# A change to a kernel

A Trainium2 kernel in raw Bass. Each change is traced through the code before it is run; then its result is given, and at the end why.

## The inputs

From the reference program:

~~~python
kernel_name = 'mk_conv_seq_d2_conv_nchw512_r4_e050a8'
~~~

The reference program's inputs, by name, type and shape:

~~~text
x: float32 [2, 128, 32, 32]
L0_conv_bn1_g: float32 [128]
L0_conv_bn1_b: float32 [128]
L0_conv_bn2_g: float32 [128]
L0_conv_bn2_b: float32 [128]
L0_conv_qw: float32 [8, 16, 16]
L0_conv_kw: float32 [8, 16, 16]
L0_conv_vw: float32 [8, 16, 16]
L0_conv_out_w: float32 [128, 128]
L0_conv_out_b: float32 [128]
L0_conv_off_dw_w: float32 [16, 1, 6, 6]
L0_conv_off_dw_b: float32 [16]
L0_conv_off_pw_w: float32 [2, 16]
L0_conv_cpb_w1: float32 [2, 32]
L0_conv_cpb_b1: float32 [32]
L0_conv_cpb_w2: float32 [32, 32]
L0_conv_cpb_b2: float32 [32]
L0_conv_cpb_w3: float32 [32, 1]
L0_conv_cpb_b3: float32 [1]
L0_conv_mlp_w1: float32 [512, 128]
L0_conv_mlp_b1: float32 [512]
L0_conv_mlp_w2: float32 [128, 512]
L0_conv_mlp_b2: float32 [128]
L1_conv_bn1_g: float32 [128]
L1_conv_bn1_b: float32 [128]
L1_conv_bn2_g: float32 [128]
L1_conv_bn2_b: float32 [128]
L1_conv_qw: float32 [8, 16, 16]
L1_conv_kw: float32 [8, 16, 16]
L1_conv_vw: float32 [8, 16, 16]
L1_conv_out_w: float32 [128, 128]
L1_conv_out_b: float32 [128]
L1_conv_off_dw_w: float32 [16, 1, 6, 6]
L1_conv_off_dw_b: float32 [16]
L1_conv_off_pw_w: float32 [2, 16]
L1_conv_cpb_w1: float32 [2, 32]
L1_conv_cpb_b1: float32 [32]
L1_conv_cpb_w2: float32 [32, 32]
L1_conv_cpb_b2: float32 [32]
L1_conv_cpb_w3: float32 [32, 1]
L1_conv_cpb_b3: float32 [1]
L1_conv_mlp_w1: float32 [512, 128]
L1_conv_mlp_b1: float32 [512]
L1_conv_mlp_w2: float32 [128, 512]
L1_conv_mlp_b2: float32 [128]
~~~

## The kernel

This version passes the check below. Parts that the changes do not touch are left out, as marked.

~~~python
from contextlib import ExitStack
import numpy as np
import concourse.bass as bass
from concourse import mybir
F32 = mybir.dt.float32
F32R = mybir.dt.float32r
BF16 = mybir.dt.bfloat16
ALU = mybir.AluOpType
ACT = mybir.ActivationFunctionType
AX_X = mybir.AxisListType.X
LAYERS, B, C, H, W = 2, 2, 128, 32, 32
G, DH = 8, 16
HW = H * W
KS, DF = 6, 4
HD = WD = 8
NKV = HD * WD
# ... lines 17 to 20 left out
PAD = H + 2
SEGS = LAYERS * B
PAIRS = G // 2
UNITS = SEGS * PAIRS
ROWS = CT = 4
STRIDES = 8
PHASES = 2 * UNITS
UNIT_STEPS = 2 * STRIDES
SEG_STEPS = PAIRS * UNIT_STEPS
ALL_STEPS = SEGS * SEG_STEPS
# ... lines 31 to 36 stand in the diff
FY_ROWS = len(PRODUCTS) * CT
BIAS_ROWS = (FY_ROWS, FY_ROWS + 1, FY_ROWS + 2)
VEC = ["bn1_g", "bn1_b", "bn2_g", "bn2_b", "out_b", "mlp_b2", "dw_b", "w1x", "w1y", "b1", "b3"]
COLS, _at = {}, 0
for _name, _n in ([(v, 1) for v in VEC] + [("mlp_b1", 4), ("dw_w", KS * KS), ("pw", 2 * 2 * PAIRS), ("qw", 128)]
                  + [("kw", 128), ("vw", 128), ("out_w", 128), ("w2", 128), ("b2_row", 128), ("w3", STRIDES * 32),
# ... lines 43 to 54 left out
BEFORE_SLOTS = {
# ... lines 56 to 59 left out
    ("act", "offset_tanh", 0): 34, ("dve", "positions", 0): 37, ("pe", "spread", 0): 36,
    ("act", "features", 0): 36, ("act", "spread_out", 0): 37, ("dve", "features_sign", 0): 39,
    ("act", "distances", 0): 38, ("act", "distances", 1): 39, ("act", "distances", 2): 40,
    ("act", "distances", 3): 41, ("dve", "hats", 0): 42, ("dve", "hats", 1): 44,
    ("pool", "hat_products", 0): 42, ("pool", "hat_products", 1): 44, ("dve", "hat_products", 0): 45,
    ("dve", "hat_products", 1): 46, ("pe", "sample", 0): 47, ("dve", "sample_out", 0): 49,
# ... lines 66 to 87 stand in the diff
    for (engine, stage, part) in list(BEFORE_SLOTS) + list(AFTER_SLOTS):
        parts[engine, stage] = max(parts.get((engine, stage), 0), part + 1)
    def put(engine, step, stage, n):
        at[engine].setdefault(step, []).append((stage, n))
# ... lines 92 to 105 stand in the diff
    for unit in range(1, UNITS):
        put("dve", UNIT_STEPS * (unit - 1) + TERMS_SLOT, "hidden_terms", unit)
    for seg in range(1, SEGS):
        for (engine, stage, part), step in BEFORE_SLOTS.items():
            put(engine, SEG_STEPS * (seg - 1) + step, stage, parts[engine, stage] * seg + part)
# ... lines 111 to 119 stand in the diff
        if step < ALL_STEPS:
            order += [("z", 2 * step), ("z", 2 * step + 1)]
        order += [(s, n) for s, n in PLAN["pe"].get(step, []) if s in RING_STAGES]
    place, filled, emptied = {}, [0] * RING, [0] * RING
    for k, (stage, n) in enumerate(order):
        pair = k % RING
        before = emptied[pair]
# ... lines 127 to 130 left out
PLACE = ring()
def build(nc, x_in, consts, weights, x_out, features_dram, fy_dram, reciprocals_dram):
    with ExitStack() as ctx:
        def sb(name, shape, dt=F32):
            return ctx.enter_context(nc.sbuf_tensor(name, shape, dt))
        def ps(name, n):
            return ctx.enter_context(nc.psum_tensor(name, [128, n], F32))
        def sem(name):
            return ctx.enter_context(nc.semaphore(name))
# ... lines 140 to 142 left out
        scale = sb("scale", [128, LAYERS, 2])
        work = sb("work", [128, HW])
        xn = xn2 = attended = work
        qpad = [sb(f"qpad{p}", [128, PAD, PAD]) for p in range(2)]
# ... lines 147 to 155 left out
        fy_part = [sb(f"fy_part{s}", [128, PAIRS, W], BF16) for s in range(3)]
        fy_rest = sb("fy_rest", [128, PAIRS, W])
        hat_x = sb("hat_x", [128, 512])
        big = sb("big", [128, MLP_PARTS * HW])
        mlp_h = big[:].rearrange("p (c n) -> p c n", n=HW)
        hat_y = big[:].rearrange("p (k n) -> p k n", k=CHUNKS)
# ... lines 162 to 168 stand in the diff
        values = [sb(f"values{p}", [128, C]) for p in range(2)]
        hx = [sb(f"hx{p}", [128, CT, STRIDES, W]) for p in range(2)]
        hy = [sb(f"hy{p}", [128, CT, STRIDES, H]) for p in range(2)]
        fy = [sb(f"fy{p}", [128, STRIDES, H], BF16) for p in range(2)]
        h1 = [sb(f"h1_{k}", [128, CT, HALF]) for k in range(H1_BUFS)]
        h2 = [sb(f"h2_{k}", [128, ROWS, HALF]) for k in range(H2_BUFS)]
# ... lines 175 to 182 left out
        scores = [ps(f"scores{k}", HALF) for k in range(2)]
        const_loaded = sem("const_loaded")
        x_loaded = [sem(f"x_loaded{b}") for b in range(B)]
        early_loaded = [sem(f"early_loaded{l}") for l in range(LAYERS)]
        late_loaded = [sem(f"late_loaded{l}") for l in range(LAYERS)]
# ... lines 188 to 199 left out
        fy_stored = sem("fy_stored")
# ... lines 201 to 203 left out
        distances_ready = sem("distances_ready")
        feat_loaded = [sem(f"feat_loaded{p}") for p in range(2)]
        fy_loaded = [sem(f"fy_loaded{p}") for p in range(2)]
        terms_ready = sem("terms_ready")
        w1y_ready = sem("w1y_ready")
        u_ready = sem("u_ready")
        pair_filled = [sem(f"pair_filled{k}") for k in range(RING)]
# ... lines 211 to 216 stand in the diff
        sums_packed = sem("sums_packed")
        reciprocal_ready = sem("reciprocal_ready")
        reciprocals_stored = sem("reciprocals_stored")
        reciprocals_spread = sem("reciprocals_spread")
        attended_ready = sem("attended_ready")
        x1_ready = sem("x1_ready")
        xn2_ready = sem("xn2_ready")
        out_stored = sem("out_stored")
        dve_order = sem("dve_order")
        act_order = sem("act_order")
        def w(l, name):
            a, b = COLS[name]
            return wts[l][:, a:b]
        def cst(name):
            a, b = CONST[name]
            return const[:, a:b]
        def bank(h):
            return slice(HALF * h, HALF * (h + 1))
        def pair_of(stage, n):
            return pairs[PLACE[stage, n][0]]
        def wait_filled(engine, stage, n):
            pair, filled, _, _ = PLACE[stage, n]
            engine.wait_ge(pair_filled[pair], filled)
        def wait_emptied(engine, stage, n):
            pair, _, _, emptied = PLACE[stage, n]
            engine.wait_ge(pair_emptied[pair], emptied)
        def conv_product(engine, seg, oy):
            q = qpad[seg % 2][:]
            taps = w(seg // B, "dw_w").rearrange("p (a k) -> p a k", a=1).broadcast_to([128, WD, KS * KS])\
                .rearrange("p o (a b) -> p o a b", a=KS)
            window = bass.AP(tensor=q.tensor, offset=q.offset + DF * oy * PAD,
                             ap=[q.ap[0], [DF, WD], [PAD, KS], [1, KS]])
            out = conv_prod[:, WD * oy:WD * (oy + 1)].rearrange("p o (a b) -> p o a b", a=KS)
            return engine.tensor_tensor(out, window, taps, ALU.mult)
# ... lines 251 to 280 stand in the diff
                if unit >= 2:
                    sp.wait_ge(h1_ready, UNIT_STEPS * (unit - 1))
                for xy, dst in ((0, hx[p]), (1, hy[p])):
                    f = features_dram[seg, xy, pair]
                    for r in range(ROWS):
                        src = bass.AP(tensor=f.tensor, offset=f.offset + CT * STRIDES * r * W,
                                      ap=[[0, HID], [1, CT * STRIDES * W]])
                        sp.dma_start(dst[HID * r:HID * (r + 1)].rearrange("p c t q -> p (c t q)"), src)\
# ... lines 289 to 302 stand in the diff
            sp.dma_start(wts[0][:, EARLY:], weights[0][:, EARLY:]).then_inc(late_loaded[0], 16)
            sp.dma_start(x[1][:], x_in[1]).then_inc(x_loaded[1], 16)
            sp.dma_start(wts[1][:, 0:EARLY], weights[1][:, 0:EARLY]).then_inc(early_loaded[1], 16)
            sp.dma_start(wts[1][:, EARLY:], weights[1][:, EARLY:]).then_inc(late_loaded[1], 16)
            for unit in range(UNITS):
                seg, pair = unit // PAIRS, unit % PAIRS
                if pair == 0:
                    store_features(seg)
                    load_features(unit)
                    store_fy(seg)
                else:
# ... lines 314 to 325 stand in the diff
                seg, part = n // 2, n % 2
                wait_emptied(pool, "q", seg)
                if seg:
                    pool.wait_ge(conv_ready, 2 * seg)
                for oy in (2 * part, 2 * part + 1):
                    conv_product(pool, seg, oy).then_inc(conv_multiplied[0], 1)
            def hat_products(n):
                seg, part = n // 2, n % 2
                pool.wait_ge(hats_ready, 2 * seg + 1)
                for k in (2 * part, 2 * part + 1):
                    pool.tensor_tensor(bilinear[:, k], hat_y[:, k], hat_x[:], ALU.mult).then_inc(bilinear_ready[0], 1)
            stages = {"conv_products": conv_products, "hat_products": hat_products}
            for p in range(2):
                pool.memset(qpad[p][:], 0.0).then_inc(borders_zeroed, 1)
            for p in range(2):
                pool.memset(fy[p][:], 1.0).then_inc(ones_set, 1)
# ... lines 342 to 347 left out
        def _(act):
            def relu2(g, j):
                wait_filled(act, "z", 2 * g + j)
                if g >= H2_BUFS:
                    act.wait_ge(bias_added, g - H2_BUFS + 1)
                emptied("z", 2 * g + j, act.activation(h2[g % H2_BUFS][:, 2 * j:2 * (j + 1)].rearrange("p r n -> p (r n)"),
                                                       pair_of("z", 2 * g + j)[:], ACT.Relu))
            def copy_scores(phase):
# ... lines 356 to 363 stand in the diff
                ordered.n += 1
                ins.then_inc(act_order, 1)
                act.wait_ge(act_order, ordered.n)
            ordered.n = 0
            def emptied(stage, n, ins):
                ins.then_inc(pair_emptied[PLACE[stage, n][0]], 1)
# ... lines 370 to 379 left out
            def conv_gelu(seg):
                act.wait_ge(conv_ready, 2 * (seg + 1))
                act.activation(conv_act[:], conv[:], ACT.Gelu, bias=w(seg // B, "dw_b")).then_inc(gelu_ready, 1)
            def offset_tanh(seg):
                wait_filled(act, "offset", seg)
                emptied("offset", seg, act.activation(tanh[:].rearrange("p c u -> p (c u)"),
                                                      pair_of("offset", seg)[:, 0:2 * PAIRS], ACT.Tanh))
            def features(seg):
# ... lines 388 to 393 left out
                act.activation(pos_log[:], pos_abs[:], ACT.Ln, bias=1.0).then_inc(logs_ready, 1)
            def spread_out(seg):
                wait_filled(act, "spread", seg)
                here = pair_of("spread", seg)
                emptied("spread", seg, act.activation(hat_x[:], here[:, bank(0)], ACT.Abs, bias=cst("neg_x")))
                emptied("spread", seg, act.activation(key_y, here[:, bank(1)], ACT.Copy))
            def distances(n):
# ... lines 401 to 412 stand in the diff
                for u in range(PAIRS):
                    rows = slice(32 * u, 32 * (u + 1))
                    emptied("keys_values", seg, act.activation(keys_t[seg % 2][rows, u], here[rows, 0:128], ACT.Copy,
                                                               scale=DH ** -0.5))
                emptied("keys_values", seg, act.activation(values[seg % 2][:], here[:, HALF:HALF + C], ACT.Copy))
            def exp(phase):
                unit, h = phase // 2, phase % 2
                act.wait_ge(max_taken_off, phase + 1)
# ... lines 421 to 446 stand in the diff
                if g and g % STRIDES == 0 and g <= ALL_STEPS:
                    copy_scores(g // STRIDES - 1)
                for name, n in PLAN["act"].get(g, []):
                    stages[name](n)
        @block.vector
        def _(dve):
            def ordered(ins):
                ordered.n += 1
                ins.then_inc(dve_order, 1)
                dve.wait_ge(dve_order, ordered.n)
            ordered.n = 0
            def emptied(stage, n, ins):
                ins.then_inc(pair_emptied[PLACE[stage, n][0]], 1)
            def first_layer(g):
                unit, h, t = g // UNIT_STEPS, g // STRIDES % 2, g % STRIDES
                if g >= H1_BUFS:
                    wait_filled(dve, "z", 2 * (g - H1_BUFS) + 1)
                if g % UNIT_STEPS == 0:
                    dve.wait_ge(terms_ready, 2 * (unit + 1))
                ys = slice(H // 2 * h, H // 2 * (h + 1))
                dve.tensor_tensor(h1[g % H1_BUFS][:].rearrange("p c (y x) -> p c y x", x=W),
                                  hx[unit % 2][:, :, t].unsqueeze(2).broadcast_to([128, CT, H // 2, W]),
                                  hy[unit % 2][:, :, t, ys].unsqueeze(3).broadcast_to([128, CT, H // 2, W]), ALU.max)\
                    .then_inc(h1_ready, 1)
            def norm1(seg):
                l, b = seg // B, seg % B
# ... lines 473 to 479 stand in the diff
                    .then_inc(xn_ready, 1)
            def conv_products(n):
                seg, part = n // 2, n % 2
                wait_emptied(dve, "q", seg)
                for oy in (HD // 2 + 2 * part, HD // 2 + 2 * part + 1):
                    conv_product(dve, seg, oy).then_inc(conv_multiplied[1], 1)
            def conv_sum(n):
                seg, part = n // 2, n % 2
                dve.wait_ge(conv_multiplied[part], HD // 2 * (seg + 1))
# ... lines 489 to 491 left out
                dve.tensor_reduce(conv[:, s], conv_prod[:, s], AX_X, ALU.add).then_inc(conv_ready, 1)
            def positions(seg):
                wait_emptied(dve, "offset", seg)
                if seg >= 1:
                    wait_filled(dve, "spread", seg - 1)
# ... lines 497 to 504 left out
                dve.tensor_tensor(pos[:], cst("gridq").unsqueeze(1).broadcast_to([128, 2 * PAIRS, W]),
                                  coord[:, 2].unsqueeze(2).broadcast_to([128, 2 * PAIRS, W]), ALU.subtract)\
                    .then_inc(pos_ready, 1)
            def features_sign(seg):
                dve.wait_ge(logs_ready, 2 * (seg + 1))
# ... lines 510 to 516 stand in the diff
                ordered(dve.tensor_tensor(fy_rest[:], y, fy_part[0][:], ALU.subtract))
                dve.tensor_copy(fy_part[1][:], fy_rest[:]).then_inc(fy_ready, 1)
                dve.wait_ge(fy_ready, 3 * seg + 2)
                dve.tensor_tensor(fy_part[2][:], fy_rest[:], fy_part[1][:], ALU.subtract).then_inc(fy_ready, 1)
            def w1y_rows(l):
                dve.wait_ge(late_loaded[l], 16)
                if l:
                    wait_filled(dve, "u_rows", l - 1)
                dve.tensor_scalar(w1y_of_key[:], cst("own_key"), w(l, "w1y"), None, ALU.mult).then_inc(w1y_ready, 1)
            def fy_weights(l):
                wait_filled(dve, "u_rows", l)
                ins = dve.scalar_tensor_tensor(out=u_full[:], in0=w(l, "b2_row"), scalar=cst("is_bias"),
# ... lines 529 to 535 left out
                ordered(dve.tensor_scalar(u_full[:], u_part[0][:], cst("part")[:, 0:1], None, ALU.mult))
                ordered(dve.scalar_tensor_tensor(out=u_rest[:], in0=u_part[1][:], scalar=cst("part")[:, 1:2], in1=u_full[:],
                                                 op0=ALU.mult, op1=ALU.add))
                dve.scalar_tensor_tensor(out=u_rows[l][:], in0=u_part[2][:], scalar=cst("part")[:, 2:3], in1=u_rest[:],
                                         op0=ALU.mult, op1=ALU.add).then_inc(u_ready, 1)
                if l == 0:
                    w1y_rows(1)
            def hats(n):
                dve.wait_ge(distances_ready, CHUNKS // 2 * (n + 1))
# ... lines 545 to 549 left out
            def hat_products(n):
                seg, part = n // 2, n % 2
                dve.wait_ge(hats_ready, 2 * seg + 2)
                for k in (CHUNKS // 2 + 2 * part, CHUNKS // 2 + 2 * part + 1):
                    dve.tensor_tensor(bilinear[:, k], hat_y[:, k], hat_x[:], ALU.mult).then_inc(bilinear_ready[1], 1)
            def sample_out(seg):
                wait_filled(dve, "sample", seg)
                if seg >= 1:
                    wait_filled(dve, "keys_values", seg - 1)
                emptied("sample", seg, dve.tensor_tensor(
                    sampled[:], pair_of("sample", seg)[:, 0:128].rearrange("p (h k) -> p h k", h=2),
                    cst("own").unsqueeze(2).broadcast_to([128, 2, NKV]), ALU.mult))
            def hidden_terms(unit):
                l, p = unit // PAIRS // B, unit % 2
                dve.wait_ge(feat_loaded[p], 16 * 2 * ROWS * (unit // 2 + 1))
                dve.tensor_scalar(hx[p][:], hx[p][:], w(l, "w1x"), w(l, "b1"), ALU.mult, ALU.add).then_inc(terms_ready, 1)
                dve.tensor_scalar(hy[p][:], hy[p][:], w(l, "w1y"), -1.0, ALU.mult, ALU.mult).then_inc(terms_ready, 1)
            def score_max(phase):
                wait_filled(dve, "scores_t", phase)
                if phase >= 2:
                    dve.wait_ge(max_taken_off, phase - 1)
# ... lines 571 to 599 stand in the diff
                for k, name in ((0, "bn1_g"), (1, "bn2_g")):
# ... lines 601 to 607 stand in the diff
            ordered(dve.memset(keys_t[0][:], 0.0))
# ... lines 609 to 615 stand in the diff
            for g in range(LAST_STEP + 1):
                if g < ALL_STEPS:
                    first_layer(g)
                for name, n in PLAN["dve"].get(g, []):
                    stages[name](n)
        @block.tensor
        def _(pe):
            def layer2(g):
# ... lines 624 to 630 stand in the diff
                for r in range(ROWS):
                    if r % 2 == 0:
                        turn("z", 2 * g + r // 2)
                    y = fy[unit % 2][key[r], t, H // 2 * h:H // 2 * (h + 1)]
                    for c in range(CT):
# ... lines 636 to 638 left out
                for r in range(ROWS):
                    for c in range(CT):
                        ins = pe.matmul(z[r][32 * c:32 * (c + 1)], w(l, "w2")[key[r], key[r]], h1[g % H1_BUFS][key[r], c],
                                        start=False, stop=True)
                    if r % 2:
                        filled("z", 2 * g + r // 2, ins)
# ... lines 645 to 667 stand in the diff
                    pe.wait_ge(pair_emptied[pair], before)
            def filled(stage, n, ins):
                ins.then_inc(pair_filled[PLACE[stage, n][0]], 1)
            def u_of_layer(l):
                pe.wait_ge(late_loaded[l], 16)
# ... lines 673 to 675 left out
            def q(seg):
                pe.wait_ge(xn_ready, seg + 1)
                turn("q", seg)
                for h in range(2):
                    ins = pe.matmul(pair_of("q", seg)[:, bank(h)], w(seg // B, "qw"), xn[:, bank(h)], start=True, stop=True)
                filled("q", seg, ins)
            def image_transpose(seg):
                turn("image_t", seg)
                for k in range(CHUNKS):
                    s = slice(128 * k, 128 * (k + 1))
                    ins = pe.transpose(pair_of("image_t", seg)[:, s], xn[:, s], cst("ident"))
                filled("image_t", seg, ins)
            def offset(seg):
# ... lines 689 to 691 left out
                for h in range(2):
                    ins = pe.matmul(pair_of("offset", seg)[NKV * h:NKV * (h + 1), 0:2 * PAIRS], conv_act[:], pw[:, h],
# ... lines 694 to 702 left out
            def sample(seg):
# ... lines 704 to 707 left out
                for k in range(CHUNKS):
                    for u in range(PAIRS):
                        ins = pe.matmul(pair_of("sample", seg)[32 * u:32 * (u + 1), 0:128],
# ... lines 711 to 713 left out
            def keys_values(seg):
                wait_emptied(pe, "sample", seg)
                turn("keys_values", seg)
                s = sampled[:].rearrange("p h k -> p (h k)")
                here = pair_of("keys_values", seg)
                pe.matmul(here[:, 0:128], w(seg // B, "kw"), s, start=True, stop=True)
                filled("keys_values", seg, pe.matmul(here[:, HALF:HALF + C], s, w(seg // B, "vw"), start=True, stop=True))
            def scores_transpose(phase):
                unit, h = phase // 2, phase % 2
                pe.wait_ge(scores_copied, phase + 1)
                turn("scores_t", phase)
                for k in range(CHUNKS // 2):
                    s = slice(128 * k, 128 * (k + 1))
                    ins = pe.transpose(pair_of("scores_t", phase)[:, s], probs[:, unit % PAIRS, bank(h)][:, s], cst("ident"))
                filled("scores_t", phase, ins)
            def max_off(phase):
                wait_emptied(pe, "scores_t", phase)
                for k in range(CHUNKS // 2):
                    for n in range(2):
                        ins = pe.matmul(scores[phase % 2][NKV * n:NKV * (n + 1), 128 * k:128 * (k + 1)],
# ... lines 734 to 778 stand in the diff
                stages[name](n)
            pe.wait_ge(setup_done, 1)
            for g in range(LAST_STEP + 1):
                if g == SEG_STEPS // 2:
                    pe.wait_ge(early_loaded[1], 16)
                    pe.wait_ge(late_loaded[1], 16)
# ... lines 785 to 793 stand in the diff
    out = np.zeros((128, WCOLS), np.float32)
    def put(name, a):
        lo, hi = COLS[name]
        out[:, lo:hi] = np.reshape(a, (128, hi - lo))
    for name in ("bn1_g", "bn1_b", "bn2_g", "bn2_b", "out_b", "mlp_b2"):
        put(name, get(name))
    put("dw_b", np.tile(get("off_dw_b"), G))
    put("w1x", np.tile(get("cpb_w1")[0], ROWS))
    put("w1y", np.tile(get("cpb_w1")[1], ROWS))
    put("b1", np.tile(get("cpb_b1"), ROWS))
    put("b2_row", np.broadcast_to(np.tile(get("cpb_b2"), CT), (128, 128)))
    put("b3", np.tile(get("cpb_b3"), 128))
    put("mlp_b1", get("mlp_b1").reshape(MLP_PARTS, 128).T)
    put("dw_w", np.tile(get("off_dw_w").reshape(DH, KS * KS), (G, 1)))
# ... lines 808 to 829 left out
def constants():
    out = np.zeros((128, CCOLS), np.float32)
    p = np.arange(128)
    def put(name, a):
        lo, hi = CONST[name]
        out[:, lo:hi] = a
# ... lines 836 to 844 left out
    of = np.full(32, -1)
    for k, (_, t) in enumerate(PRODUCTS):
        of[CT * k:CT * (k + 1)] = t
    for t, k in enumerate(BIAS_ROWS):
        of[k] = t
# ... lines 850 to 853 left out
def kernel(**inputs):
# ... lines 855 to 857 left out
    weights = np.zeros((LAYERS, 128, WCOLS), np.float32)
    for l in range(LAYERS):
        weights[l] = lay_out_weights(lambda name: np.asarray(inputs[f"L{l}_conv_{name}"]))
    arrays = {"x_dram": np.ascontiguousarray(np.asarray(inputs["x"]).reshape(B, C, HW)),
              "consts_dram": constants(), "weights_dram": weights}
# ... lines 863 to 870 stand in the diff
~~~

## The check

Each version is built for the chip and then run in the instruction-level simulator with its race detector on. The run must end, and the outputs must be finite and agree with the reference within bounds. A version can fail by a data race, a semaphore race, a deadlock, NaN or inf, wrong values, a read of memory that it has not written, or a refusal by the build. The simulator fills memory that was never written with NaN and refuses most reads of bytes that still belong to an earlier tile.

## Change 1, to the kernel above

~~~diff
--- before.py
+++ after.py
@@ -31,6 +31,7 @@
 HALF = HW // 2
 CHUNKS = HW // 128
 MLP_PARTS = FF // 128
+UPS = MLP_PARTS // 2
 H1_BUFS = H2_BUFS = 3
 RING = 3
 PRODUCTS = ((0, 0), (0, 1), (0, 2), (1, 0), (1, 1), (2, 0))
@@ -66,22 +67,23 @@
     ("pe", "keys_values", 0): 50, ("act", "keys_values_out", 0): 50,
 }
 AFTER_SLOTS = {
-    ("pe", "exp_sums", 0): 3, ("act", "exp_sums_out", 0): 3, ("pe", "attend", 0): 4,
-    ("act", "attend_out", 0): 4, ("dve", "reciprocal", 0): 8, ("dve", "divide", 0): 12, ("pe", "project", 0): 12,
-    ("dve", "residual1", 0): 14, ("pe", "mlp_up", 0): 14, ("act", "mlp_gelu", 0): 14, ("pe", "mlp_up", 1): 15,
-    ("act", "mlp_gelu", 1): 15, ("pe", "mlp_up", 2): 19, ("act", "mlp_gelu", 2): 19, ("pe", "mlp_up", 3): 20,
-    ("act", "mlp_gelu", 3): 20, ("pe", "mlp_down", 0): 22, ("dve", "residual2", 0): 24,
+    ("pe", "attend", 0): 4, ("act", "attend_out", 0): 4, ("dve", "reciprocal", 0): 8, ("dve", "divide", 0): 11,
+    ("pe", "project", 0): 11, ("dve", "residual1", 0): 13, ("pe", "mlp_up", 0): 13, ("act", "mlp_gelu", 0): 13,
+    ("pe", "mlp_up", 1): 14, ("act", "mlp_gelu", 1): 14, ("pe", "mlp_down", 0): 16, ("dve", "residual2", 0): 18,
 }
 SOFTMAX_SLOTS = {("pe", "scores_t"): 1, ("dve", "score_max"): 3, ("pe", "max_off"): 2, ("act", "exp"): 2}
 TERMS_SLOT = 12
 PROLOGUE = {
     "pe": ["q", "image_t", "offset", "spread", "u_rows"],
     "act": ["q_out", "image_t_out", "conv_gelu", "offset_tanh", "features", "spread_out"] + ["distances"] * 4,
-    "dve": ["norm1", "conv_products", "conv_products", "conv_sum", "conv_sum", "positions", "features_sign",
-            "fy_weights", "hidden_terms", "hats", "hats", "hat_products", "hat_products"],
+    "dve": ["norm1", "w1y_rows", "conv_products", "conv_products", "conv_sum", "conv_sum", "positions", "features_sign",
+            "fy_weights", "hidden_terms"],
     "pool": ["conv_products", "conv_products", "hat_products", "hat_products"],
 }
-LATE = {"pe": ["sample", "keys_values"], "act": ["keys_values_out"], "dve": ["sample_out"]}
+LATE_SLOTS = {("dve", "hats", 0): 1, ("dve", "hats", 1): 1, ("dve", "hat_products", 0): 2, ("dve", "hat_products", 1): 2,
+              ("pe", "sample", 0): 3, ("dve", "sample_out", 0): 4, ("pe", "keys_values", 0): 5,
+              ("act", "keys_values_out", 0): 5}
+QK_STRIDE = 6
 def plan():
     at = {e: {} for e in ("pe", "act", "dve", "pool")}
     parts = {}
@@ -92,14 +94,14 @@
     for engine, stages in PROLOGUE.items():
         for k, stage in enumerate(stages):
             put(engine, -1, stage, stages[:k].count(stage))
-    for engine, stages in LATE.items():
-        for stage in stages:
-            put(engine, 0, stage, 0)
+    for (engine, stage, n), step in LATE_SLOTS.items():
+        put(engine, step, stage, n)
     put("pe", 20, "u_rows", 1)
     put("dve", 21, "fy_weights", 1)
-    for seg in range(SEGS):
+    for half in range(2 * SEGS):
+        end = SEG_STEPS * (half // 2 + 1) - STRIDES * (1 - half % 2)
         for (engine, stage, part), step in AFTER_SLOTS.items():
-            put(engine, SEG_STEPS * (seg + 1) + step, stage, parts[engine, stage] * seg + part)
+            put(engine, end + step, stage, parts[engine, stage] * half + part)
     for phase in range(PHASES):
         for (engine, stage), step in SOFTMAX_SLOTS.items():
             put(engine, STRIDES * (phase + 1) + step, stage, phase)
@@ -111,9 +113,9 @@
     return at
 PLAN = plan()
 LAST_STEP = max(max(at) for at in PLAN.values())
-RELEASES = {"spread": 2, "keys_values": 5}
+RELEASES = {"spread": 2, "keys_values": 5, "attend": 2, "mlp_up": 2}
 RING_STAGES = ("u_rows", "q", "image_t", "offset", "spread", "sample", "keys_values", "scores_t", "attend",
-               "exp_sums", "project", "mlp_up", "mlp_down")
+               "project", "mlp_up", "mlp_down")
 def ring():
     order = [(s, n) for s, n in PLAN["pe"][-1] if s in RING_STAGES]
     for step in range(LAST_STEP + 1):
@@ -162,7 +164,7 @@
         bilinear = hat_y
         att_sum = sb("att_sum", [128, HW])
         att_den = sb("att_den", [128, HW])
-        packed_sums = sb("packed_sums", [128, G * HW // 128])
+        packed_sums = sb("packed_sums", [128, G * HALF // 128])
         key_y = work[:, 0:512]
         sampled = sb("sampled", [128, 2, NKV])
         keys_t = [sb(f"keys_t{p}", [128, PAIRS, 128]) for p in range(2)]
@@ -211,6 +213,7 @@
         pair_emptied = [sem(f"pair_emptied{k}") for k in range(RING)]
         h1_ready = sem("h1_ready")
         bias_added = sem("bias_added")
+        qk_added = sem("qk_added")
         scores_copied = sem("scores_copied")
         max_taken_off = sem("max_taken_off")
         exp_ready = sem("exp_ready")
@@ -251,30 +254,27 @@
         block = ctx.enter_context(nc.Block())
         @block.sync
         def _(sp):
-            def invert_sums(seg):
-                wait_emptied(sp, "exp_sums", seg)
+            def invert_sums(half):
+                pair, _, _, emptied = PLACE["attend", half]
+                sp.wait_ge(pair_emptied[pair], emptied - 1)
                 n = packed_sums[:].shape[1]
-                den = att_den[:]
-                src = bass.AP(tensor=den.tensor, offset=den.offset, ap=[[DH * den.ap[0][0], G], [n, HW // n], [1, n]])
+                den = att_den[:, bank(half % 2)]
+                src = bass.AP(tensor=den.tensor, offset=den.offset, ap=[[DH * den.ap[0][0], G], [n, HALF // n], [1, n]])
                 sp.dma_start(packed_sums[:], src).then_inc(sums_packed, 16)
-                sp.wait_ge(reciprocal_ready, seg + 1)
-                r = reciprocals_dram[seg]
+                sp.wait_ge(reciprocal_ready, half + 1)
+                r = reciprocals_dram[half]
                 sp.dma_start(bass.AP(tensor=r.tensor, offset=r.offset, ap=[[n, 128], [1, n]]), packed_sums[:])\
                     .then_inc(reciprocals_stored, 16)
-                sp.wait_ge(reciprocals_stored, 16 * (seg + 1))
-                src = bass.AP(tensor=r.tensor, offset=r.offset, ap=[[HW, G], [0, DH], [1, HW]])
-                sp.dma_start(att_den[:], src).then_inc(reciprocals_spread, 16)
+                sp.wait_ge(reciprocals_stored, 16 * (half + 1))
+                src = bass.AP(tensor=r.tensor, offset=r.offset, ap=[[HALF, G], [0, DH], [1, HALF]])
+                sp.dma_start(den, src).then_inc(reciprocals_spread, 16)
             def store_features(seg):
                 sp.wait_ge(feat_ready, seg + 1)
                 sp.dma_start(features_dram[seg].rearrange("c u k q -> k (c u) q"), feat[:]).then_inc(feat_stored, 16)
             def store_fy(seg):
                 sp.wait_ge(fy_ready, 3 * (seg + 1))
-                d = fy_dram[seg]
-                for p, (s, _) in enumerate(PRODUCTS):
-                    for r in range(ROWS):
-                        dst = bass.AP(tensor=d.tensor, offset=d.offset + (r * FY_ROWS + CT * p) * STRIDES * H,
-                                      ap=[[H, CT * STRIDES], [ROWS * FY_ROWS * STRIDES * H, PAIRS], [1, H]])
-                        sp.dma_start(dst, fy_part[s][32 * r:32 * (r + 1)]).then_inc(fy_stored, 16)
+                for s in range(3):
+                    sp.dma_start(fy_dram[seg, s].rearrange("u k q -> k u q"), fy_part[s][:]).then_inc(fy_stored, 16)
             def load_features(unit):
                 seg, pair, p = unit // PAIRS, unit % PAIRS, unit % 2
                 sp.wait_ge(feat_stored, 16 * (seg + 1))
@@ -289,14 +289,22 @@
                             .then_inc(feat_loaded[p], 16)
             def load_fy(unit):
                 seg, pair, p = unit // PAIRS, unit % PAIRS, unit % 2
-                sp.wait_ge(fy_stored, 16 * len(PRODUCTS) * ROWS * (seg + 1))
+                sp.wait_ge(fy_stored, 16 * 3 * (seg + 1))
                 if unit < 2:
                     sp.wait_ge(ones_set, p + 1)
                 else:
                     wait_filled(sp, "z", 2 * UNIT_STEPS * (unit - 1) - 1)
-                for r in range(ROWS):
-                    sp.dma_start(fy[p][32 * r:32 * r + FY_ROWS].rearrange("p t q -> p (t q)"), fy_dram[seg, pair, r])\
-                        .then_inc(fy_loaded[p], 16)
+                for s in range(3):
+                    d, at = fy_dram[seg, s, pair], [k for k, (part, _) in enumerate(PRODUCTS) if part == s]
+                    for r in range(ROWS):
+                        rows = slice(32 * r + CT * at[0], 32 * r + CT * (at[-1] + 1))
+                        src = bass.AP(tensor=d.tensor, offset=d.offset + CT * STRIDES * H * r,
+                                      ap=[[0, len(at)], [STRIDES * H, CT], [1, STRIDES * H]])
+                        sp.dma_start(fy[p][rows].rearrange("p t q -> p (t q)"), src).then_inc(fy_loaded[p], 16)
+            def store_out(half):
+                b, h = half // 2 % B, half % 2
+                wait_emptied(sp, "mlp_down", half)
+                sp.dma_start(x_out[b][:, bank(h)], x[b][:, bank(h)]).then_inc(out_stored, 16)
             sp.dma_start(x[0][:], x_in[0]).then_inc(x_loaded[0], 16)
             sp.dma_start(wts[0][:, 0:EARLY], weights[0][:, 0:EARLY]).then_inc(early_loaded[0], 16)
             sp.dma_start(const[:], consts).then_inc(const_loaded, 16)
@@ -314,12 +322,15 @@
                     load_features(unit)
                 load_fy(unit)
                 if pair == 1 and seg:
-                    invert_sums(seg - 1)
-            invert_sums(SEGS - 1)
-            for b in range(B):
-                wait_emptied(sp, "mlp_down", SEGS - B + b)
-                sp.dma_start(x_out[b], x[b][:]).then_inc(out_stored, 16)
-            sp.wait_ge(out_stored, 16 * B)
+                    invert_sums(2 * (seg - 1) + 1)
+                if pair == 3:
+                    invert_sums(2 * seg)
+            store_out(2 * (SEGS - B))
+            store_out(2 * (SEGS - B) + 1)
+            invert_sums(2 * SEGS - 1)
+            store_out(2 * SEGS - 2)
+            store_out(2 * SEGS - 1)
+            sp.wait_ge(out_stored, 16 * 2 * B)
         @block.gpsimd
         def _(pool):
             def conv_products(n):
@@ -356,8 +367,9 @@
                 unit, h = phase // 2, phase % 2
                 seg = unit // PAIRS
                 act.wait_ge(bias_added, STRIDES * (phase + 1))
+                act.wait_ge(qk_added, phase + 1)
                 if seg:
-                    wait_filled(act, "attend", seg - 1)
+                    wait_filled(act, "attend", 2 * (seg - 1) + h)
                 act.activation(probs[:, unit % PAIRS, bank(h)], scores[phase % 2][:], ACT.Identity, bias=w(seg // B, "b3"))\
                     .then_inc(scores_copied, 1)
             def ordered(ins):
@@ -401,12 +413,11 @@
                 wait_emptied(act, "spread", n // 4)
                 for k in (2 * (n % 4), 2 * (n % 4) + 1):
                     act.activation(hat_y[:, k], key_y, ACT.Abs, bias=cst("neg_y")[:, k:k + 1]).then_inc(distances_ready, 1)
-            def exp_sums_out(seg):
-                wait_filled(act, "exp_sums", seg)
-                emptied("exp_sums", seg, act.activation(att_den[:], pair_of("exp_sums", seg)[:], ACT.Copy))
-            def attend_out(seg):
-                wait_filled(act, "attend", seg)
-                emptied("attend", seg, act.activation(att_sum[:], pair_of("attend", seg)[:], ACT.Copy))
+            def attend_out(half):
+                wait_filled(act, "attend", half)
+                here, h = pair_of("attend", half), half % 2
+                emptied("attend", half, act.activation(att_den[:, bank(h)], here[:, bank(0)], ACT.Copy))
+                emptied("attend", half, act.activation(att_sum[:, bank(h)], here[:, bank(1)], ACT.Copy))
             def keys_values_out(seg):
                 wait_filled(act, "keys_values", seg)
                 here = pair_of("keys_values", seg)
@@ -421,26 +432,26 @@
                 act.activation(probs[:, unit % PAIRS, bank(h)], scores[phase % 2][:], ACT.Exp, bias=w(unit // PAIRS // B, "b3"))\
                     .then_inc(exp_ready, 1)
             def mlp_gelu(n):
-                seg, c = n // MLP_PARTS, n % MLP_PARTS
+                half, part = n // UPS, n % UPS
                 wait_filled(act, "mlp_up", n)
-                emptied("mlp_up", n, act.activation(mlp_h[:, c], pair_of("mlp_up", n)[:], ACT.Gelu,
-                                                    bias=w(seg // B, "mlp_b1")[:, c:c + 1]))
+                for k in range(2):
+                    c = 2 * part + k
+                    emptied("mlp_up", n, act.activation(mlp_h[:, c, bank(half % 2)], pair_of("mlp_up", n)[:, bank(k)], ACT.Gelu,
+                                                        bias=w(half // 2 // B, "mlp_b1")[:, c:c + 1]))
             stages = {"q_out": q_out, "image_t_out": image_t_out, "conv_gelu": conv_gelu,
                       "offset_tanh": offset_tanh, "features": features, "spread_out": spread_out,
-                      "distances": distances, "attend_out": attend_out, "exp_sums_out": exp_sums_out,
+                      "distances": distances, "attend_out": attend_out,
                       "keys_values_out": keys_values_out, "exp": exp,
                       "mlp_gelu": mlp_gelu}
             act.wait_ge(setup_done, 1)
             ordered(act.activation(conv_act[:, 0:1], keys_t[0][:, 0, 0:1], ACT.Gelu))
             act.wait_ge(const_loaded, 16)
             act.wait_ge(early_loaded[0], 16)
-            act.wait_ge(late_loaded[0], 16)
             for name, n in PLAN["act"][-1]:
                 stages[name](n)
             for g in range(LAST_STEP + 1):
                 if g == SEG_STEPS // 2:
                     act.wait_ge(early_loaded[1], 16)
-                    act.wait_ge(late_loaded[1], 16)
                 if g < ALL_STEPS:
                     for j in range(2):
                         relu2(g, j)
@@ -473,7 +484,8 @@
                 if seg < B:
                     dve.wait_ge(x_loaded[b], 16)
                 else:
-                    wait_emptied(dve, "mlp_down", seg - B)
+                    for h in range(2):
+                        wait_emptied(dve, "mlp_down", 2 * (seg - B) + h)
                 if seg:
                     dve.wait_ge(distances_ready, CHUNKS * seg)
                 dve.tensor_scalar(xn[:], x[b][:], scale[:, l, 0:1], w(l, "bn1_b"), ALU.mult, ALU.add)\
@@ -510,7 +522,7 @@
                 dve.tensor_tensor(feat[:], pos_sign[:], pos_log[:], ALU.mult).then_inc(feat_ready, 1)
                 dve.wait_ge(feat_ready, seg + 1)
                 if seg:
-                    dve.wait_ge(fy_stored, 16 * len(PRODUCTS) * ROWS * seg)
+                    dve.wait_ge(fy_stored, 16 * 3 * seg)
                 y = feat[:, PAIRS:2 * PAIRS]
                 dve.tensor_copy(fy_part[0][:], y).then_inc(fy_ready, 1)
                 dve.wait_ge(fy_ready, 3 * seg + 1)
@@ -571,29 +583,30 @@
                 emptied("scores_t", phase, dve.tensor_reduce(
                     neg_max[phase % 2][:], pair_of("scores_t", phase)[:, 0:HALF].rearrange("p (n j) -> p n j", j=NKV), AX_X,
                     ALU.max, negate=True))
-            def reciprocal(seg):
-                dve.wait_ge(sums_packed, 16 * (seg + 1))
+            def reciprocal(half):
+                dve.wait_ge(sums_packed, 16 * (half + 1))
                 dve.reciprocal(packed_sums[:], packed_sums[:]).then_inc(reciprocal_ready, 1)
-            def divide(seg):
-                dve.wait_ge(reciprocals_spread, 16 * (seg + 1))
-                wait_emptied(dve, "attend", seg)
-                if seg + 1 < SEGS:
-                    dve.wait_ge(distances_ready, CHUNKS * (seg + 2))
-                dve.tensor_tensor(attended[:], att_sum[:], att_den[:], ALU.mult).then_inc(attended_ready, 1)
-            def residual1(seg):
-                l, b = seg // B, seg % B
-                wait_filled(dve, "project", seg)
-                emptied("project", seg, dve.scalar_tensor_tensor(
-                    out=x[b][:], in0=pair_of("project", seg)[:], scalar=w(l, "out_b"), in1=x[b][:],
+            def divide(half):
+                here = bank(half % 2)
+                dve.wait_ge(reciprocals_spread, 16 * (half + 1))
+                wait_emptied(dve, "attend", half)
+                if half // 2 + 1 < SEGS:
+                    dve.wait_ge(distances_ready, CHUNKS * (half // 2 + 2))
+                dve.tensor_tensor(attended[:, here], att_sum[:, here], att_den[:, here], ALU.mult).then_inc(attended_ready, 1)
+            def residual1(half):
+                l, b, here = half // 2 // B, half // 2 % B, bank(half % 2)
+                wait_filled(dve, "project", half)
+                emptied("project", half, dve.scalar_tensor_tensor(
+                    out=x[b][:, here], in0=pair_of("project", half)[:, 0:HALF], scalar=w(l, "out_b"), in1=x[b][:, here],
                     op0=ALU.add, op1=ALU.add))
-                wait_emptied(dve, "project", seg)
-                dve.tensor_scalar(xn2[:], x[b][:], scale[:, l, 1:2], w(l, "bn2_b"), ALU.mult, ALU.add)\
+                wait_emptied(dve, "project", half)
+                dve.tensor_scalar(xn2[:, here], x[b][:, here], scale[:, l, 1:2], w(l, "bn2_b"), ALU.mult, ALU.add)\
                     .then_inc(xn2_ready, 1)
-            def residual2(seg):
-                b = seg % B
-                wait_filled(dve, "mlp_down", seg)
-                emptied("mlp_down", seg, dve.scalar_tensor_tensor(
-                    out=x[b][:], in0=pair_of("mlp_down", seg)[:], scalar=w(seg // B, "mlp_b2"), in1=x[b][:],
+            def residual2(half):
+                l, b, here = half // 2 // B, half // 2 % B, bank(half % 2)
+                wait_filled(dve, "mlp_down", half)
+                emptied("mlp_down", half, dve.scalar_tensor_tensor(
+                    out=x[b][:, here], in0=pair_of("mlp_down", half)[:, 0:HALF], scalar=w(l, "mlp_b2"), in1=x[b][:, here],
                     op0=ALU.add, op1=ALU.add))
             def set_up(l):
                 dve.wait_ge(early_loaded[l], 16)
@@ -601,7 +614,7 @@
                     ordered(dve.tensor_scalar(scale[:, l, k:k + 1], w(l, name), float(1.0 / np.sqrt(1.0 + EPS)), None,
                                               ALU.mult))
             stages = {"norm1": norm1, "conv_sum": conv_sum, "positions": positions, "fy_weights": fy_weights,
-                      "features_sign": features_sign, "hats": hats, "conv_products": conv_products,
+                      "features_sign": features_sign, "hats": hats, "w1y_rows": w1y_rows, "conv_products": conv_products,
                       "hat_products": hat_products, "sample_out": sample_out, "hidden_terms": hidden_terms,
                       "score_max": score_max, "divide": divide, "reciprocal": reciprocal,
                       "residual1": residual1, "residual2": residual2}
@@ -609,7 +622,6 @@
             dve.memset(keys_t[1][:], 0.0).then_inc(setup_done, 1)
             dve.wait_ge(const_loaded, 16)
             set_up(0)
-            w1y_rows(0)
             for name, n in PLAN["dve"][-1]:
                 stages[name](n)
             set_up(1)
@@ -624,7 +636,7 @@
                 unit, h, t = g // UNIT_STEPS, g // STRIDES % 2, g % STRIDES
                 l = unit // PAIRS // B
                 if g % UNIT_STEPS == 0:
-                    pe.wait_ge(fy_loaded[unit % 2], 16 * ROWS * (unit // 2 + 1))
+                    pe.wait_ge(fy_loaded[unit % 2], 16 * 3 * ROWS * (unit // 2 + 1))
                     pe.wait_ge(u_ready, l + 1)
                 z = [pair_of("z", 2 * g + r // 2)[:, bank(r % 2)] for r in range(ROWS)]
                 key = [slice(32 * r, 32 * (r + 1)) for r in range(ROWS)]
@@ -645,23 +657,24 @@
             def layer3(g):
                 phase, t = g // STRIDES, g % STRIDES
                 l = g // (SEG_STEPS * B)
+                if t == 0 and phase >= 2:
+                    pe.wait_ge(exp_ready, phase - 1)
                 for j in range(2):
                     wait_emptied(pe, "z", 2 * g + j)
                 for r in range(ROWS):
                     ins = pe.matmul(scores[phase % 2][32 * r:32 * (r + 1)], w(l, "w3")[:, 32 * t:32 * (t + 1)],
-                                    h2[g % H2_BUFS][:, r], start=False, stop=t == STRIDES - 1, skip_group_check=True)
+                                    h2[g % H2_BUFS][:, r], start=t == 0, stop=t == STRIDES - 1, skip_group_check=True)
                 ins.then_inc(bias_added, 1)
-            def scores_start(phase):
+            def queries_keys(phase):
                 unit, h = phase // 2, phase % 2
                 seg, u = unit // PAIRS, unit % PAIRS
-                if phase >= 2:
-                    pe.wait_ge(exp_ready, phase - 1)
                 wait_emptied(pe, "keys_values", seg)
                 for c in range(CT):
                     k = slice(32 * c, 32 * (c + 1))
-                    pe.matmul(scores[phase % 2][k], keys_t[seg % 2][:, u, k],
-                              qpad[seg % 2][:, 1 + H // 2 * h:1 + H // 2 * (h + 1), 1:W + 1],
-                              start=True, stop=False, skip_group_check=True)
+                    ins = pe.matmul(scores[phase % 2][k], keys_t[seg % 2][:, u, k],
+                                    qpad[seg % 2][:, 1 + H // 2 * h:1 + H // 2 * (h + 1), 1:W + 1],
+                                    start=False, stop=False, skip_group_check=True)
+                ins.then_inc(qk_added, 1)
             def turn(stage, n):
                 pair, _, before, _ = PLACE[stage, n]
                 if before:
@@ -734,45 +747,40 @@
                                         neg_max[phase % 2][:, 2 * k + n:2 * k + n + 1].broadcast_to([128, NKV]),
                                         cst("ident"), start=False, stop=True, skip_group_check=True)
                 ins.then_inc(max_taken_off, 1)
-            def over_keys(stage, seg, keys_to_channels):
-                pe.wait_ge(exp_ready, 2 * PAIRS * (seg + 1))
-                turn(stage, seg)
-                for h in range(2):
+            def attend(half):
+                seg, h = half // 2, half % 2
+                pe.wait_ge(exp_ready, 2 * PAIRS * (seg + 1) - 1 + h)
+                turn("attend", half)
+                for k, of in enumerate((lambda u: cst("ones"), lambda u: values[seg % 2][:, 32 * u:32 * (u + 1)])):
                     for u in range(PAIRS):
-                        ins = pe.matmul(pair_of(stage, seg)[32 * u:32 * (u + 1), bank(h)], keys_to_channels(u),
+                        ins = pe.matmul(pair_of("attend", half)[32 * u:32 * (u + 1), bank(k)], of(u),
                                         probs[:, u, bank(h)], start=True, stop=True)
-                filled(stage, seg, ins)
-            def exp_sums(seg):
-                over_keys("exp_sums", seg, lambda u: cst("ones"))
-            def attend(seg):
-                over_keys("attend", seg, lambda u: values[seg % 2][:, 32 * u:32 * (u + 1)])
-            def project(seg):
-                pe.wait_ge(attended_ready, seg + 1)
-                turn("project", seg)
-                for h in range(2):
-                    ins = pe.matmul(pair_of("project", seg)[:, bank(h)], w(seg // B, "out_w"), attended[:, bank(h)],
-                                    start=True, stop=True)
-                filled("project", seg, ins)
+                filled("attend", half, ins)
+            def project(half):
+                pe.wait_ge(attended_ready, half + 1)
+                turn("project", half)
+                filled("project", half, pe.matmul(pair_of("project", half)[:, 0:HALF], w(half // 2 // B, "out_w"),
+                                                  attended[:, bank(half % 2)], start=True, stop=True))
             def mlp_up(n):
-                seg, c = n // MLP_PARTS, n % MLP_PARTS
-                pe.wait_ge(xn2_ready, seg + 1)
+                half, part = n // UPS, n % UPS
+                pe.wait_ge(xn2_ready, half + 1)
                 turn("mlp_up", n)
-                for h in range(2):
-                    ins = pe.matmul(pair_of("mlp_up", n)[:, bank(h)], w(seg // B, "mlp_w1")[:, 128 * c:128 * (c + 1)],
-                                    xn2[:, bank(h)], start=True, stop=True)
+                for k in range(2):
+                    c = 2 * part + k
+                    ins = pe.matmul(pair_of("mlp_up", n)[:, bank(k)], w(half // 2 // B, "mlp_w1")[:, 128 * c:128 * (c + 1)],
+                                    xn2[:, bank(half % 2)], start=True, stop=True)
                 filled("mlp_up", n, ins)
-            def mlp_down(seg):
-                turn("mlp_down", seg)
+            def mlp_down(half):
+                turn("mlp_down", half)
+                for part in range(UPS):
+                    wait_emptied(pe, "mlp_up", UPS * half + part)
                 for c in range(MLP_PARTS):
-                    wait_emptied(pe, "mlp_up", MLP_PARTS * seg + c)
-                for h in range(2):
-                    for c in range(MLP_PARTS):
-                        ins = pe.matmul(pair_of("mlp_down", seg)[:, bank(h)], w(seg // B, "mlp_w2")[:, 128 * c:128 * (c + 1)],
-                                        mlp_h[:, c, bank(h)], start=c == 0, stop=c == MLP_PARTS - 1)
-                filled("mlp_down", seg, ins)
+                    ins = pe.matmul(pair_of("mlp_down", half)[:, 0:HALF], w(half // 2 // B, "mlp_w2")[:, 128 * c:128 * (c + 1)],
+                                    mlp_h[:, c, bank(half % 2)], start=c == 0, stop=c == MLP_PARTS - 1)
+                filled("mlp_down", half, ins)
             stages = {"u_rows": u_of_layer, "q": q, "image_t": image_transpose, "offset": offset, "spread": spread,
                       "sample": sample, "keys_values": keys_values, "scores_t": scores_transpose, "max_off": max_off,
-                      "attend": attend, "exp_sums": exp_sums, "project": project, "mlp_up": mlp_up, "mlp_down": mlp_down}
+                      "attend": attend, "project": project, "mlp_up": mlp_up, "mlp_down": mlp_down}
             pe.wait_ge(const_loaded, 16)
             pe.wait_ge(early_loaded[0], 16)
             for name, n in PLAN["pe"][-1]:
@@ -785,9 +793,9 @@
                 if g < ALL_STEPS:
                     layer2(g)
                 if 1 <= g <= ALL_STEPS:
-                    if g % STRIDES == 1:
-                        scores_start(g // STRIDES)
                     layer3(g - 1)
+                    if (g - 1) % STRIDES == QK_STRIDE:
+                        queries_keys((g - 1) // STRIDES)
                 for name, n in PLAN["pe"].get(g, []):
                     stages[name](n)
 def lay_out_weights(get):
@@ -863,8 +871,8 @@
     args = [nc.dram_tensor(n, a.shape, F32, kind="ExternalInput").ap() for n, a in arrays.items()]
     out = nc.dram_tensor("out_dram", (B, C, HW), F32, kind="ExternalOutput").ap()
     features = nc.dram_tensor("features_dram", (SEGS, 2, PAIRS, 2 * NKV, W), F32, kind="Internal").ap()
-    fy_parts = nc.dram_tensor("fy_dram", (SEGS, PAIRS, ROWS, FY_ROWS, STRIDES * H), BF16, kind="Internal").ap()
-    reciprocals = nc.dram_tensor("reciprocals_dram", (SEGS, G, HW), F32, kind="Internal").ap()
+    fy_parts = nc.dram_tensor("fy_dram", (SEGS, 3, PAIRS, 2 * NKV, H), BF16, kind="Internal").ap()
+    reciprocals = nc.dram_tensor("reciprocals_dram", (2 * SEGS, G, HALF), F32, kind="Internal").ap()
     build(nc, *args, out, features, fy_parts, reciprocals)
     r = run_bass_kernel_spmd(nc, [arrays], core_ids=[0])
     return r.results[0]["out_dram"].reshape(B, C, H, W)
~~~

### Trace

1. The hunks, in order.
 - Constants: `UPS = 2`. AFTER_SLOTS loses exp_sums and now runs per half. PROLOGUE dve gains `w1y_rows` and loses hats and hat_products. LATE_SLOTS and QK_STRIDE are new.
 - plan/ring: 8 halves. RELEASES gains attend 2 and mlp_up 2.
 - `packed_sums` shrinks to [128, 32]. Semaphore `qk_added` is new.
 - SP: invert_sums, store_fy, load_fy and store_out, with DRAM layouts changed to match.
 - ACT: copy_scores, attend_out, mlp_gelu, and the late_loaded waits removed.
 - DVE: norm1, features_sign, reciprocal through residual2, w1y_rows moved.
 - PE: layer2 count, layer3 start flag, queries_keys, attend, project, mlp.

2. Plan arithmetic. SEGS=4, PAIRS=4, UNITS=16, STRIDES=8, UNIT_STEPS=16, SEG_STEPS=64, ALL_STEPS=256. For half 0, `end` = 64-8 = 56; for half 1 it is 64; for half 7, 256. Attend for half 0 falls at step 60 and needs `exp_ready >= 2*4*1-1+0 = 7`. Exp of phase 6 (unit 3, h=0) sits at 8*7+2 = 58 and is the seventh. Half 1 attends at 68 and needs 8; phase 7's exp is at 66. Both fit. Phase 6 being seventh also covers phases 0, 2, 4, since ACT is FIFO and exp runs in phase order.

3. Score accumulation. Previously queries_keys opened each bank with `start=True`. Now layer3 at t=0 has `start=t == 0` on four matmuls writing partitions 32r to 32r+32, a quadrant each, so each clears only its own quadrant. The Trainium skill's PSUM page puts the cleared region at bank × quadrants written. Does every column get a first write? `h2[..][:, r]` is HALF=512 wide, the whole bank, and M=32. Then queries_keys accumulates at t=6, after layer3(g-1) with (g-1)%8==6, and t=7 follows. `stop=True` at t=7 is the last; max_off uses start=False afterwards with skip_group_check, as before. The guard `exp_ready >= phase-1` for phase>=2 moved into layer3 at t==0, before the first write of that bank. Closed.

4. Is qk_added needed in order? PE does qk at g=8p+7, layer3 t=7 at g=8p+8. ACT copy_scores at g=8(p+1) waits bias_added 8(p+1) and qk_added p+1. Both increments sit on the last of four matmuls, in program order. Layer2's waits at t=7 do not depend on copy_scores(p). Closed.

5. queries_keys needs `wait_emptied(pe, "keys_values", seg)`. For seg 0 the first call is at g=7. LATE_SLOTS puts keys_values at PE step 5, act keys_values_out at 5, sample_out DVE at 4, sample PE at 3, hats DVE at 1, hat_products at 2. Does ACT reach step 5 without needing PE step 7? ACT at g=5 does relu2(5), filled by layer2(5) on PE at step 5. PE's step-3 sample waits bilinear from DVE step 2 and Pool. DVE step 2 does first_layer(2), without z wait as H1_BUFS=3. PE at step 5: keys_values waits sample emptied by DVE step 4. DVE step 4 has first_layer(4), waiting z 2*(1)+1=3, filled at PE step 1. No circle. qpad[seg%2] for a later segment is a separate buffer, and qpad of the same parity is rewritten one segment later, by q_out in lines left out; q(seg+2)'s slot lies in the left-out BEFORE_SLOTS, so its exact guard is not shown. For seg+1 running while seg is used, parity differs.

6. Late sampling against buffers. bilinear = hat_y = `big`, which is also mlp_h. In the prologue Pool's hat_products waits `hats_ready 2*seg+1`, incremented by DVE at step 1 now; Pool has nothing else, so it waits without cycle. In the steady segment: mlp_h of half 0 (of seg 0) is written at step 56+13=69 and read at 72, half 1 at 77 to 80. hat_y of the next segment: distances at steps 38 to 41 of segment window, sample at 47. So seg 1's hats use `big` in steps 38–47, before step 69; seg 2's at 64+38=102, after 80. But half 0 of seg s has end=56, and gelu at 69; distinct. Does ACT's distances at 102 order behind mlp_down's read of mlp_h at 80? ACT's distances waits on spread; PE issued spread at 100 after mlp_down at 80, and PE completes in order, so spread's fill follows. And mlp_gelu's write at 69 follows sample(1) at 47: PE fill of mlp_up at 69 follows sample in PE order. Pool and DVE readers of hat_y finished before sample. Closed.

7. `work` aliases xn, xn2, attended and key_y. Divide(half 0) at step 67 writes attended[:, 0:512]; project at 67 reads; residual1 at 69 writes xn2[:, 0:512]; mlp_up at 69, 70 reads it. Divide(half 1) at 75 writes columns 512+. Does divide overwrite key_y of seg 1 in use? `distances_ready >= 8*(half//2+2)` = 16 for seg 0 covers. xn2 half 0 write at 69 follows project's fill through `wait_filled(dve,"project")`. norm1 of seg 2 rewrites all of work: in BEFORE_SLOTS, left out, but offset_tanh at 34 places it below 34, and DVE's steps 64+ onward. mlp_up of half 1 reads xn2 at 77, 78; norm1 waits mlp_down emptied for `2*(seg-B)+h`, seg=2: halves 0 and 1, i.e. seg 0. For seg 2 the work buffer was last used by seg 0's halves 0, 1: covered. For seg 1 (seg<B) work was last used by distances of seg 0, waited. For seg 3: halves 2, 3. Good. Would norm1 for seg 2 at 64+small precede residual2 of half 1 at 82? Residual2(1) is DVE step 82, i.e. slot 18 in that window. norm1 would need slot >=18 or the DVE would wait on itself. The slot stands in left-out lines 56 to 59; the old residual2 sat at slot 24, and the old norm1 waited on it from the same engine, so norm1 lay at or beyond 24 unless that line changed; it did not. Closed.

8. att_den and att_sum per half. attend_out(0) at 60 writes columns 0:512, SP invert_sums(0) waits `emptied - 1`. RELEASES attend=2: first increment is the att_den copy on ACT. Is that wait exact? Increments on one pair semaphore come from users in turn; the pair's previous user must be emptied before attend fills, so value emptied-1 means the first copy, ACT being in order. Could the race detector object to an intermediate value? Both increments are on ACT in order. Columns rewritten by attend_out(2) at 124: needs divide(0) at 67 done reading. ACT at 124 waits attend(2) fill by PE at 124, after project(0), which waited attended_ready 1. Ordered.

9. SP order. At unit 3: load_fy(3), then invert_sums(0). Then unit 4: store_features(1), load_features(4), store_fy(1); load_features waits `h1_ready 16*3=48`; then load_fy(4) waits z of unit 2's end (step 47). Unit 5's load waits h1_ready 64, then load_fy(5) waits z through `2*16*4-1=127`, step 63, then invert_sums(1). hidden_terms for unit 4 sits at DVE step 16*3+12 = 60 and needs feat_loaded of unit 4. SP, though, is inside invert_sums(0), placed after unit 3: it waits attend_out's first copy (ACT 60) and reciprocal_ready 1, issued by DVE reciprocal at 56+8 = 64. DVE at step 60 waits feat_loaded for unit 4, which SP issues only after invert_sums(0).

10. Is unit 4 really after invert_sums(0)? The loop is `for unit in range(UNITS)`: unit 3 has pair == 3, giving `invert_sums(2 * seg)` at the end of iteration 3; `load_features(unit)` for unit 4 comes in iteration 4. The plan line is `for unit in range(1, UNITS): put("dve", UNIT_STEPS * (unit - 1) + TERMS_SLOT, ...)`, with TERMS_SLOT = 12 an unchanged context line: 48+12=60. hidden_terms waits `feat_loaded[0] >= 16*2*4*(4//2+1) = 384`, three loads of parity 0: units 0, 2, 4. So DVE at 60 needs SP past invert_sums(0), and SP there needs `reciprocal_ready >= 1`, from DVE step 64.11. Followed to the end: SP holds at `sp.wait_ge(reciprocal_ready, half + 1)` with half=0. The only increment is `reciprocal(0)`, in `PLAN["dve"][64]`. The DVE block issues stages in step order and holds at step 60 in hidden_terms(4). The first increment of unit 4's features is behind SP's hold. The old code called invert_sums(0) after unit 5, with its reciprocal at 64+8 = 72, and the next terms (unit 6) only at 92, so that order had no cycle. The odd half keeps that: reciprocal(1) at 72. Only the even half, shifted 8 steps earlier and called one unit earlier, crosses the terms slot. The loop is the same on every schedule, since both engines run fixed programs.

12. Remaining places, briefly.
 - fy counts: store 3 per segment; load 3 parts × 4 rows = 12 DMAs, matching `16 * 3 * ROWS`. Rows for part 0 are 0:12, part 1 12:20, part 2 20:24, matching PRODUCTS in CT=4 blocks; FY_ROWS=24, so the bias ones at 24 to 26 stay.
 - packed_sums: 8*512/128 = 32 columns; DRAM [8, 8, 512] fits.
 - w1y_rows(0) still waits late_loaded[0] itself, so DVE's order stays sound. ACT's late wait is dropped, but ACT reads weights such as b3 and mlp_b1 after PE work that, through u_of_layer, waited late_loaded.
 - PSUM: attend writes 512 columns per bank, each quadrant its own group; legal.

13. Weighing. No earlier data fault appears before step 60, and the SP/DVE cycle at units 3 and 4 is met on every schedule. The forecast is that execution stops around DVE step 60, with SP waiting for the reciprocal and DVE for unit 4's features.

Verdict before the run: it deadlocks (chance of passing: 4 in 100).

### Result

The version deadlocked.

~~~text
DeadlockException: Deadlock detected!
simulate(): machine quiescent with 45 timeline(s) still parked — deadlock:
  core 0 I-1063: parked on SemWait { wait: SyncWait { sync_type: semaphore, id: 133, ant_name: Some("pair_filled0"), wait_mode: sem_ge_imm, wait_value: Some(49), wait_reg: None }, receive_overhead_ns: 4 }
  core 0 I-162: parked on SemWait { wait: SyncWait { sync_type: semaphore, id: 146, ant_name: Some("reciprocal_ready"), wait_mode: sem_ge_imm, wait_value: Some(1), wait_reg: None }, receive_overhead_ns: 0 }
  core 0 I-2837: parked on SemWait { wait: SyncWait { sync_type: semaphore, id: 126, ant_name: Some("feat_loaded0"), wait_mode: sem_ge_imm, wait_value: Some(384), wait_reg: None }, receive_overhead_ns: 7 }
  core 0 I-557: parked on SemWait { wait: SyncWait { sync_type: semaphore, id: 138, ant_name: Some("pair_emptied2"), wait_mode: sem_ge_imm, wait_value: Some(76), wait_reg: None }, receive_overhead_ns: 8 }
  core 0 I-6383: parked on SemWait { wait: SyncWait { sync_type: semaphore, id: 139, ant_name: Some("h1_ready"), wait_mode: sem_ge_imm, wait_value: Some(62), wait_reg: None }, receive_overhead_ns: 29 }
[cut]
~~~

## Trying a fix

Steps 9 to 11 found it: I-162 is `reciprocal_ready` at 1 in `invert_sums(0)`, and I-2837 is `feat_loaded0` at 384 in `hidden_terms(4)`. Unit 4's loads must be issued before that inversion. Half 6 then needs a call behind the loop.

~~~diff
--- before.py
+++ after.py
@@ -322,10 +322,9 @@
                     load_features(unit)
                 load_fy(unit)
-                if pair == 1 and seg:
-                    invert_sums(2 * (seg - 1) + 1)
-                if pair == 3:
-                    invert_sums(2 * seg)
+                if pair < 2 and seg:
+                    invert_sums(2 * (seg - 1) + pair)
             store_out(2 * (SEGS - B))
             store_out(2 * (SEGS - B) + 1)
+            invert_sums(2 * SEGS - 2)
             invert_sums(2 * SEGS - 1)
             store_out(2 * SEGS - 2)
~~~

Unit 4's loads wait only for work up to step 47, so `hidden_terms(4)` at step 60 can pass and `reciprocal(0)` at 64 follows. Unit 5's loads need step 63 and are used at 76; half 1 is inverted behind them, for `divide(1)` at 75. Halves 0 to 7 each still get one call, in order. The main risk is a fault past step 60 that the deadlock hid, in the half-wise buffers or ring turns; none shows in the printed lines. Chance of passing: 83 in 100.

The patched version passed the check.

The run confirms that the order of SP's program was the fault and that no second one lay behind it in the simulator; the patched version was not run on a chip. The patch cures the cycle and keeps every half-wise part of the change. It gives up only the earlier place of the even inversions: those of halves 0, 2 and 4 now queue behind the next segment's stores and first loads, and that of half 6 behind the output stores of halves 4 and 5. The added call for half 6 was not tested alone.

## Why change 1 failed

The rule comes from the code: each engine's printed program blocks at its waits, so no request queued behind a wait may be needed before the increment that ends it. Before the change, the one inversion of a segment stood behind the loads of the next segment's first two units. A chip would hang too (not run); the Trainium skill's page on debugging hangs names unsatisfiable semaphore waits as a cause.

The trace in hindsight. The forecast was right. Step 10, with the count begun in step 9, decided it. Step 11, whose number runs on from the end of step 10, has one false statement: "called one unit earlier". The old call for segment 0 came at `pair == 1 and seg`, after unit 5; the new call comes after unit 3, two units earlier. The cycle is unaffected. Step 3 misnames the old opener of the banks: the removed `scores_start` held `start=True`, while `queries_keys` is new in this change; the conclusion of that step does not rest on the name. Step 7 inferred the slot of `norm1`, step 8 relied on ring accounting in left-out lines, and step 12 took the removed ACT waits as covered without the printed split at `EARLY`. The patched version keeps those parts, and its pass settles the doubts for the simulator only.

To carry over. When a blocking wait is added to or moved within one engine's program, compare the place of the increment it awaits with the places at which other engines need work queued behind that wait.
